# A change to a kernel

A Trainium2 kernel in Tile. Each change is traced through the code before it is run; then its result is given, and at the end why.

## The inputs

From the reference program:

~~~python
kernel_name = 'mk_seq_preln_d2_jaxref_r4_9938b0'
~~~

The reference program's inputs, by name, type and shape:

~~~text
L0_attn_x: float32 [4, 1024, 256]
L0_attn_W_qkv: float32 [256, 768]
L0_attn_W_out: float32 [256, 256]
L0_ffn_gate_w: float32 [256, 8]
L0_ffn_gate_b: float32 [8]
L0_ffn_rw1: float32 [8, 256, 512]
L0_ffn_rb1: float32 [8, 512]
L0_ffn_rw2: float32 [8, 256, 512]
L0_ffn_rb2: float32 [8, 512]
L0_ffn_rw3: float32 [8, 512, 256]
L0_ffn_rb3: float32 [8, 256]
L0_ffn_sw1: float32 [2, 256, 512]
L0_ffn_sb1: float32 [2, 512]
L0_ffn_sw2: float32 [2, 256, 512]
L0_ffn_sb2: float32 [2, 512]
L0_ffn_sw3: float32 [2, 512, 256]
L0_ffn_sb3: float32 [2, 256]
L1_attn_wq: float32 [256, 256]
L1_attn_bq: float32 [256]
L1_attn_wk: float32 [256, 256]
L1_attn_bk: float32 [256]
L1_attn_wv: float32 [256, 256]
L1_attn_bv: float32 [256]
L1_attn_wo: float32 [256, 256]
L1_attn_bo: float32 [256]
L1_attn_gamma: float32 [256]
L1_attn_beta: float32 [256]
L1_ffn_gate_w: float32 [256, 8]
L1_ffn_experts: float32 [8, 256, 256]
~~~

## The kernel

This version passes the check below. Parts that the changes do not touch are left out, as marked.

~~~python
from contextlib import ExitStack
import concourse.bass as bass
import concourse.tile as tile
from concourse import mybir
from concourse._compat import with_exitstack
from concourse.masks import make_identity
F32 = mybir.dt.float32
F32R = mybir.dt.float32r
BF16 = mybir.dt.bfloat16
I32 = mybir.dt.int32
U32 = mybir.dt.uint32
AF = mybir.ActivationFunctionType
ALU = mybir.AluOpType
AX = mybir.AxisListType
PSUM = bass.MemoryType.PSUM
P = 128
D = 256
NB = 4
S = 1024
NT = NB * S // P
UT = 4
UN = UT * P
NU = NT // UT
H = 16
DH = 16
WIN = 64
E = 8
FF = 512
NF = FF // P
CAP = S // E
EPS = 1e-5
CLIP = 1e-6
NEG = -1e30
# ... lines 34 to 67 left out
):
    nc = tc.nc
    mm = nc.tensor.matmul
    const = ctx.enter_context(tc.tile_pool(name="const", bufs=1))
    small = ctx.enter_context(tc.tile_pool(name="small", bufs=3))
    work = ctx.enter_context(tc.tile_pool(name="work", bufs=3))
    psa = ctx.enter_context(tc.tile_pool(name="psa", bufs=3, space=PSUM))
    psb = ctx.enter_context(tc.tile_pool(name="psb", bufs=1, space=PSUM))
    def two_banks():
        return psa.tile([P, 1024], F32, tag="two", name="two")
    def acc_bank():
        return psb.tile([P, 512], F32, tag="acc", name="acc")
    def misc_bank():
        return psb.tile([P, 512], F32, tag="misc", name="misc")
    def one_bank():
        turns.append(0)
        return acc_bank() if len(turns) % 2 else misc_bank()
# ... lines 85 to 88 left out
    for i in range(NT):
        xt = const.tile([P, D], F32, tag=f"x{i}", name=f"x{i}")
        nc.sync.dma_start(out=xt, in_=x_rows[i * P : (i + 1) * P, :])
        x_t.append(xt)
    ident = const.tile([P, P], F32, tag="ident", name="ident")
    make_identity(nc, ident)
    identb = const.tile([P, P], BF16, tag="identb", name="identb")
    make_identity(nc, identb)
    eps_t = const.tile([P, 1], F32, tag="eps", name="eps_t")
    nc.vector.memset(eps_t, EPS)
    dsel = const.tile([P, P], F32, tag="dsel", name="dsel")
# ... lines 100 to 103 left out
        compare_op=ALU.not_equal,
        fill=1.0,
        base=-DH,
        pattern=[[-32, 4], [0, 32]],
        channel_multiplier=1,
    )
    minus_row = const.tile([P, 1], F32, tag="minus_row", name="minus_row")
    nc.vector.tensor_reduce(minus_row, dsel, AX.X, ALU.max, negate=True)
    mv_all = const.tile([P, NT, 2], F32, tag="mv_all", name="mv_all")
    rstd_all = const.tile([P, NT], F32, tag="rstd_all", name="rstd_all")
    def note(i: int):
        st = small.tile([P, 6], F32, tag="st", name="st")
        nc.vector.bn_stats(st, x_t[i])
        nc.vector.bn_aggr(mv_all[:, i, :], st)
    def roots(i0: int, i1: int):
        std = small.tile([P, NT], F32, tag="std", name="std")
        nc.scalar.activation(std[:, i0:i1], mv_all[:, i0:i1, 1], AF.Sqrt, bias=eps_t)
        nc.vector.reciprocal(rstd_all[:, i0:i1], std[:, i0:i1])
    def normalise(*args, **kw):
        for _ in normalise_steps(*args, **kw):
            pass
    def normalise_steps(
        u: int, xnT, base: int, each=None, into=None, bank=one_bank
    ):
        for j in range(UT):
            i = u * UT + j
            xn = into(i) if into else work.tile([P, D], F32, tag="xn", name="xn")
            nc.vector.tensor_scalar(
                xn, x_t[i], mv_all[:, i, 0:1], rstd_all[:, i : i + 1], ALU.subtract, ALU.mult
            )
            if each is not None:
                each(i, xn)
            tp = bank()
            for kc in range(2):
                nc.tensor.transpose(tp[:, kc * P : (kc + 1) * P], xn[:, kc * P : (kc + 1) * P], ident)
            nc.scalar.copy(
                xnT[:, :, (i - base) * P : (i - base + 1) * P],
                tp[:, : 2 * P].rearrange("p (k t) -> p k t", k=2),
            )
            yield
    with ExitStack() as lc:
        wpool = lc.enter_context(tc.tile_pool(name="a0_w", bufs=1))
        pool = lc.enter_context(tc.tile_pool(name="a0", bufs=2))
        ST = S // P
        WK = WIN + P
        wv_t = wpool.tile([P, 2, D], F32, name="wv0_t")
# ... lines 150 to 153 left out
        with tc.tile_pool(name="a0_raw", bufs=1) as rpool:
            for n in range(2):
                w_raw = rpool.tile([P, 2, D], F32, name=f"w_raw{n}")
# ... lines 157 to 160 left out
                w_t = wpool.tile([P, 2, D], F32, name=f"wqk_t{n}")
                for kc in range(2):
                    for j in range(2):
                        half = slice(j * P, (j + 1) * P)
                        (nc.vector if j else nc.gpsimd).tensor_copy(
                            w_t[:, kc, half].rearrange("p (r g d) -> p g r d", r=4, d=DH),
                            w_raw[:, kc, half].rearrange("p (g r d) -> p g r d", r=4, d=DH),
                        )
                wqk_t.append(w_t)
        wo_t = wpool.tile([P, 2, D], F32, name="wo0_t")
        nc.scalar.dma_start(out=wo_t, in_=w_out.rearrange("(k p) e -> p k e", p=P))
        mask_q = wpool.tile([P, 2, WK], BF16, name="mask_q")
        nc.gpsimd.memset(mask_q, 0.0)
        nc.gpsimd.affine_select(
            out=mask_q, in_=mask_q, compare_op=ALU.is_ge, fill=NEG,
            base=-1, pattern=[[0, 2], [1, WK]], channel_multiplier=-1,
        )
        nc.gpsimd.affine_select(
            out=mask_q, in_=mask_q, compare_op=ALU.is_ge, fill=NEG,
            base=WIN, pattern=[[0, 2], [-1, WK]], channel_multiplier=1,
        )
        low_rows = wpool.tile([P, 1], F32, name="low_rows")
        spread = wpool.tile([P, P], F32, name="spread")
        nc.gpsimd.memset(spread, 0.0)
        nc.gpsimd.affine_select(
            out=spread.rearrange("p (r c) -> p r c", r=4)[:, :, :DH],
            in_=spread.rearrange("p (r c) -> p r c", r=4)[:, :, :DH],
            compare_op=ALU.not_equal, fill=1.0,
            base=0, pattern=[[-32, 4], [-1, DH]], channel_multiplier=1,
        )
        nc.vector.tensor_reduce(low_rows, spread, AX.X, ALU.max)
        q_buf, k_buf = [], []
        for n in range(2):
            q = wpool.tile([P, 4, S], F32, name=f"qT{n}")
            nc.gpsimd.memset(q[:, 1::2], 0.0)
            q_buf.append(q)
            k = wpool.tile([P, 4, S], F32, name=f"kT{n}")
            nc.gpsimd.memset(k[:, 1::2], 0.0)
            nc.vector.tensor_scalar(k[:, 1::2], k[:, 1::2], minus_row, None, ALU.add)
            k_buf.append(k)
        vals = {}
        def project(u: int):
            b, uu = divmod(u, S // UN)
            ahead = list(range((u + 1) * UT, (u + 4) * UT)) if u in (1, 4) else []
            xnT = pool.tile([P, 2, UN], F32, tag="xnT", name="xnT_a0")
            yield from normalise_steps(u, xnT, u * UT, bank=misc_bank)
            cols = slice(uu * UN, (uu + 1) * UN)
            q, k = q_buf[b % 2], k_buf[b % 2]
            for n in range(2):
                for j in range(2):
                    ps = two_banks()[:, :UN]
                    for kc in range(2):
                        mm(
                            ps,
                            lhsT=wqk_t[n][:, kc, j * P : (j + 1) * P],
# ... lines 216 to 219 left out
                    if n:
# ... lines 221 to 223 left out
                        high = pool.tile([P, UN], F32, tag="high", name="high")
                        nc.scalar.copy(high, ps)
                    else:
                        high = q[:, 2 * j, cols]
                        nc.scalar.activation(high, ps, AF.Copy, scale=DH**-0.5)
                    for r in range(4):
                        nc.sync.dma_start(
                            out=(k if n else q)[32 * r : 32 * r + DH, 2 * j + 1, cols],
                            in_=high[32 * r + DH : 32 * r + 32],
                        )
# ... lines 234 to 237 left out
            for jp in range(UT // 2):
                ps = two_banks()
                for jj in range(2):
                    j = 2 * jp + jj
                    for kc in range(2):
                        mm(
                            ps[:, jj * 512 : jj * 512 + D],
                            lhsT=xnT[:, kc, j * P : (j + 1) * P],
# ... lines 246 to 249 left out
                for jj in range(2):
                    v = pool.tile([P, H, 32], F32, tag="v0", name="v0", bufs=11)
# ... lines 252 to 265 left out
        def products(mask, lo: int, n: int, gp: int, left, l0: int, right, r0: int):
            scs = [two_banks(), two_banks()]
            banks = [scs[r // 2][:, (r % 2) * 512 : (r % 2) * 512 + 2 * WK] for r in range(4)]
            parts = [bk.rearrange("p (g c) -> p g c", g=2)[:, :, lo : lo + n] for bk in banks]
            if mask is not None:
                for part in parts:
                    mm(
                        part, lhsT=identb, rhs=mask[:, :, lo : lo + n], start=True, stop=False,
                        skip_group_check=True,
                    )
            rows = 32 if mask is None else DH
            for gg in range(2):
                g = 2 * gp + gg
                for r in range(4):
                    mm(
                        parts[r][:, gg, :],
                        lhsT=left[32 * r : 32 * r + rows, g, l0 : l0 + P],
                        rhs=right[32 * r : 32 * r + rows, g, r0 : r0 + n],
                        start=(mask is None and gg == 0),
                        stop=(gg == 1),
                        skip_group_check=True,
                    )
            return [
                sc.rearrange("p (r c) -> p r c", r=2)[:, :, : 2 * WK].rearrange(
                    "p r (g c) -> p r g c", g=2
                )[:, :, :, lo : lo + n]
                for sc in scs
            ]
        tops = {}
        def maxima(i: int, gp: int):
            b, t = divmod(i, ST)
            lo = 0 if t else WIN
            q, k = q_buf[b % 2], k_buf[b % 2]
            scs = products(mask_q, lo, WK - lo, gp, q, t * P, k, t * P - WIN + lo)
            if gp == 0:
                tops[i] = small.tile([P, 4, 4], F32, tag="top0", name="top0")
            for ab in range(2):
                nc.vector.tensor_reduce(
                    tops[i][:, 2 * ab : 2 * ab + 2, 2 * gp : 2 * gp + 2], scs[ab], AX.X, ALU.max
                )
        def put_maxima(i: int):
            b, t = divmod(i, ST)
            ps = misc_bank()
            nc.tensor.transpose(ps[:H, :P], tops.pop(i).rearrange("p r g -> p (r g)"), ident)
            topT = small.tile([H, P], F32, tag="topT", name="topT")
            nc.vector.tensor_copy(topT, ps[:H, :P])
            for r in range(4):
                nc.sync.dma_start(
                    out=q_buf[b % 2][32 * r + DH : 32 * r + DH + 1, :, t * P : (t + 1) * P],
                    in_=topT[4 * r : 4 * r + 4, :],
                )
        def weigh(i: int, gp: int):
            b, t = divmod(i, ST)
            n = WK if t < ST - 1 else P
            scs = products(None, 0, n, gp, k_buf[b % 2], t * P, q_buf[b % 2], t * P)
            pt = pool.tile([P, 4, 2, WK], F32, tag=f"pT{gp}", name=f"pT{gp}", bufs=3)
            for ab in range(2):
                nc.scalar.activation(pt[:, 2 * ab : 2 * ab + 2, :, :n], scs[ab], AF.Exp)
            heads = pt.rearrange("p r g c -> p (r g) c")
            nc.gpsimd.affine_select(
                out=heads[:, :, :P], in_=heads[:, :, :P], compare_op=ALU.is_ge, fill=0.0,
                base=0, pattern=[[0, 8], [1, P]], channel_multiplier=-1,
            )
            nc.gpsimd.affine_select(
                out=heads[:, :, WIN:n], in_=heads[:, :, WIN:n], compare_op=ALU.is_ge, fill=0.0,
                base=-1, pattern=[[0, 8], [-1, n - WIN]], channel_multiplier=1,
            )
            return pt
        def sums(i: int, gp: int, pt, before, oT_ps):
            for gg in range(2):
                g = 2 * gp + gg
                for r in range(4):
                    mm(
                        oT_ps[32 * r : 32 * r + 32, g * P : (g + 1) * P],
                        lhsT=vals[i][:, 4 * g + r, :],
                        rhs=pt[:, r, gg, :P],
                        start=True,
                        stop=(before is None),
                        skip_group_check=True,
                    )
                if before is None:
                    continue
                for r in range(4):
                    mm(
                        oT_ps[32 * r : 32 * r + 32, g * P : g * P + WIN],
                        lhsT=vals[i - 1][:, 4 * g + r, :],
                        rhs=before[:, r, gg, P:],
                        start=False,
                        stop=True,
                        skip_group_check=True,
                    )
        def put_out(i: int, oT):
# ... lines 358 to 361 left out
            rec = small.tile([P, H, 1], F32, tag="rec0", name="rec0")
            nc.vector.reciprocal(rec[:, :, 0], by_head[:, :, DH])
            c = pool.tile([P, D], F32, tag="ctx", name="ctx0")
# ... lines 365 to 374 left out
            cT = pool.tile([P, 2, P], F32, tag="cT", name="cT0")
# ... lines 376 to 382 left out
        AHEAD = 3
        outs, between = [], []
        def some(n: int):
            for _ in range(n):
                jobs = outs or between
                if jobs and next(jobs[0], jobs) is jobs:
                    jobs.pop(0)
# ... lines 390 to 404 left out
        for i in range(NT + 1):
# ... lines 406 to 430 left out
            if i:
                oT = work.tile([P, 512], F32, tag="oT", name="oT0", bufs=2)
# ... lines 433 to 437 left out
    def paced(ins, other):
        tc.add_manual_dep(
            ins,
            other.name,
            mybir.DependencyInfo(mybir.DependencyClass.Sync, mybir.DependencyReason.DATA),
            reason="pace",
        )
    fc = ctx.enter_context(ExitStack())
    fpool = fc.enter_context(tc.tile_pool(name="f1_w", bufs=1))
    fdram = fc.enter_context(tc.tile_pool(name="f1_d", bufs=1, space=bass.MemoryType.DRAM))
    GB = 2
    GE = GB * E
    TB = S // P
    GT = GB * TB
    gw1 = fpool.tile([P, 2, E], F32, name="gw1")
    nc.sync.dma_start(out=gw1, in_=gate1_w.rearrange("(k p) e -> p k e", p=P))
    expert_no_i = fpool.tile([P, E], I32, name="expert_no_i")
    nc.gpsimd.iota(expert_no_i, pattern=[[1, E]], base=0, channel_multiplier=0)
    expert_no = fpool.tile([P, 1, E], F32, name="expert_no")
    nc.vector.tensor_copy(expert_no[:, 0, :], expert_no_i)
    first_slot = fpool.tile([P, 1, E], F32, name="first_slot")
    nc.vector.tensor_scalar(first_slot, expert_no, float(CAP), -1.0, ALU.mult, ALU.add)
    place1_i = fpool.tile([P, 1], I32, name="place1_i")
    nc.gpsimd.iota(place1_i, pattern=[[0, 1]], base=1, channel_multiplier=1)
    place1 = fpool.tile([P, 1], F32, name="place1")
    nc.vector.tensor_copy(place1, place1_i)
    gates = fpool.tile([P, NT, E], F32, name="gates")
    xn_d = [fdram.tile([S, D], F32, name=f"xn_d{b}") for b in range(NB)]
    y_d = [fdram.tile([E * CAP + 1, D], F32, name=f"y_d{b}") for b in range(NB)]
    rank_d = [fdram.tile([S * E, 1], F32, name=f"rank_d{b}") for b in range(GB)]
    none = fpool.tile([P, S * E // P], F32, name="none")
# ... lines 469 to 475 left out
    ones1 = fpool.tile([P, P], F32, name="ones1")
    nc.gpsimd.memset(ones1, 1.0)
    ffn0 = ExitStack()
    with ExitStack() as lc:
        wpool = ffn0.enter_context(tc.tile_pool(name="f0_w", bufs=1))
        spool = ffn0.enter_context(tc.tile_pool(name="f0_s", bufs=2))
        pool = ffn0.enter_context(tc.tile_pool(name="f0", bufs=2))
        f0pool = pool
        SPARE = 4
        kept = ExitStack()
        kpool = kept.enter_context(tc.tile_pool(name="f0_k", bufs=1))
        xnT = wpool.tile([P, 2, NT * P], F32, name="xnT_f0")
        dram = fc.enter_context(tc.tile_pool(name="f0_d", bufs=1, space=bass.MemoryType.DRAM))
        NE = E + 2
        BT = 2 * P
        NTILE = 2 * NT + E - 1
        PAIRS = (NTILE - E - 1) // 2
        NBLK = NTILE - PAIRS
# ... lines 494 to 499 left out
        xs_d = dram.tile([NTILE * P, D], F32, name="xs_d")
        ys_d = dram.tile([NTILE * P, D], F32, name="ys_d")
        gw = wpool.tile([P, 2, E], F32, name="gw")
        nc.sync.dma_start(out=gw, in_=gate0_w.rearrange("(k p) e -> p k e", p=P))
        gb = wpool.tile([P, E], F32, name="gb")
        nc.gpsimd.dma_start(out=gb, in_=gate0_b.partition_broadcast(P))
        sb3_b = wpool.tile([P, D], F32, name="sb3_b")
        for k in range(2):
            t = pool.tile([P, D], F32, tag="yr0", name="sb3_k", bufs=7)
# ... lines 509 to 514 left out
        down_i = wpool.tile([P, E], I32, name="down_i")
        nc.gpsimd.iota(down_i, pattern=[[-1, E]], base=E, channel_multiplier=0)
        down = wpool.tile([P, 1, E], F32, name="down")
        nc.vector.tensor_copy(down[:, 0, :], down_i)
        before_m = wpool.tile([P, P], BF16, name="before_m")
# ... lines 520 to 524 left out
        ones_b = wpool.tile([P, P], BF16, name="ones_b")
        nc.gpsimd.memset(ones_b, 1.0)
        full_i = wpool.tile([P, NT], I32, name="full_i")
        nc.gpsimd.iota(full_i, pattern=[[P, NT]], base=0, channel_multiplier=0)
        full = wpool.tile([P, 1, NT], F32, name="full")
        nc.vector.tensor_copy(full[:, 0, :], full_i)
        blk_i = wpool.tile([P, NBLK], I32, name="blk_i")
# ... lines 532 to 535 left out
        blk = wpool.tile([P, NBLK, 1], F32, name="blk")
        nc.vector.tensor_copy(blk[:, :, 0], blk_i)
        number = wpool.tile([P, 1, E], F32, name="number")
        nc.vector.tensor_scalar(number, down, -1.0, float(E), ALU.mult, ALU.add)
        picked = [wpool.tile([P, NT, E], F32, name=f"picked{k}") for k in range(2)]
        weight = [fpool.tile([P, NT, 1], F32, name=f"weight{k}") for k in range(2)]
        marks = wpool.tile([P, NT, E], BF16, name="marks")
        logits = wpool.tile([P, NT, E], F32, name="logits")
# ... lines 544 to 565 left out
        def choose():
            def t2(name):
                return small.tile([P, NT, 1], F32, tag=f"{name}_g", name=name)
            def wide(a):
                return a.to_broadcast([P, NT, E])
# ... lines 571 to 574 left out
            pr = wpool.tile([P, NT, E], F32, name="pr")
# ... lines 576 to 580 left out
            for k in range(2):
                v.tensor_reduce(weight[k][:, :, 0], pr, AX.X, ALU.max)
                eq = wpool.tile([P, NT, E], F32, tag="by_expert", name=f"eq{k}")
# ... lines 584 to 591 left out
        def kept_rows(i: int):
            xn_all.append(kpool.tile([P, D], F32, name=f"xn_kept{i}"))
            return xn_all[i]
        def load_expert(epool, w1, w2, w3):
            w1_t = epool.tile([P, 2, FF], F32, tag="w1", name="w1_t")
            nc.sync.dma_start(out=w1_t, in_=w1.rearrange("(k p) f -> p k f", p=P))
            w2_t = epool.tile([P, 2, FF], F32, tag="w2", name="w2_t")
            nc.sync.dma_start(out=w2_t, in_=w2.rearrange("(k p) f -> p k f", p=P))
            w3_t = epool.tile([P, NF, D], F32, tag="w3", name="w3_t")
            nc.sync.dma_start(out=w3_t, in_=w3.rearrange("(f p) d -> p f d", p=P))
            return w1_t, w2_t, w3_t
        def shared(*args):
            for _ in shared_steps(*args):
                pass
        def shared_steps(e: int, weights, u: int):
            w1_t, w2_t, w3_t = weights
            cols = slice(u * UN, (u + 1) * UN)
            glu = f0pool.tile([P, NF, UN], F32, tag="glu", name="glu")
            for f in range(NF):
# ... lines 611 to 620 left out
                act = f0pool.tile([P, UN], F32, tag="act", name="act", bufs=3)
# ... lines 622 to 650 left out
        for n, (rb, sb) in enumerate(((rb1, sb1), (rb2, sb2))):
            b_raw = wpool.tile([NE, FF], F32, name=f"b_raw{n}")
# ... lines 653 to 655 left out
        first = load_expert(spool, sw1[0], sw2[0], sw3[0])
        zeros = wpool.tile([P, 1, D], F32, name="zeros")
# ... lines 658 to 664 left out
        for u in range(NU):
            normalise(u, xnT, 0, into=kept_rows)
            gate(u)
            if u == 0:
                for n, b_raw in enumerate(b_raws):
# ... lines 670 to 676 left out
                    bt = wpool.tile([P, NF, NE], F32, name=f"bT{n}")
# ... lines 678 to 701 left out
        pos = wpool.tile([P, NT + 1, E], F32, name="pos")
        nc.vector.tensor_copy(pos, pos_ps)
        v = nc.vector
        over = wpool.tile([P, E, NT], F32, tag="by_expert", name="over")
# ... lines 706 to 711 left out
        tiles = wpool.tile([P, 2, E], F32, name="tiles")
# ... lines 713 to 716 left out
        single = wpool.tile([P, E], F32, name="single")
# ... lines 718 to 722 left out
        for step in (1, 2, 4, 8):
            sums = wpool.tile([P, 2 * E], F32, name=f"ends{step}")
# ... lines 725 to 727 left out
        gap = wpool.tile([P, 1], F32, name="gap")
# ... lines 729 to 731 left out
        begins = wpool.tile([P, 2, E], F32, name="begins")
        v.tensor_tensor(begins.rearrange("p o e -> p (o e)"), ends, lens, ALU.subtract)
        v.tensor_scalar(begins, begins, float(P), None, ALU.mult)
        paired = wpool.tile([P, 1, E], F32, name="paired")
# ... lines 736 to 738 left out
        behind = wpool.tile([P, NT, E], F32, tag="by_expert", name="behind")
# ... lines 740 to 746 left out
        for k in range(2):
            v.tensor_tensor(picked[k], picked[k], pos[:, :NT, :], ALU.mult)
            slot_f = wpool.tile([P, NT], F32, name=f"slot_f{k}")
            v.tensor_reduce(slot_f, picked[k], AX.X, ALU.add)
            slot = fpool.tile([P, NT], I32, name=f"slot{k}")
            v.tensor_copy(slot, slot_f)
            slots.append(slot)
        ended = wpool.tile([P, NBLK, 2 * E], F32, name="ended")
# ... lines 755 to 760 left out
        owner = wpool.tile([P, NBLK, 1], F32, name="owner")
        v.tensor_reduce(owner[:, :, 0], ended, AX.X, ALU.add)
        v.tensor_scalar(owner, owner, 2.0 * E - 1.0, None, ALU.min)
        lone = wpool.tile([P, NBLK, 1], F32, name="lone")
        v.tensor_scalar(lone, owner, float(E), -float(E), ALU.is_ge, ALU.mult)
        v.tensor_tensor(owner, owner, lone, ALU.add)
        past = wpool.tile([P, NBLK, E], F32, name="past")
        owner_i = wpool.tile([P, NBLK], I32, name="owner_i")
# ... lines 769 to 776 left out
        for n in range(2):
            bb = wpool.tile([P, NF, NBLK], F32, name=f"b_blk{n}")
            for f in range(NF):
                by_e = pool.tile([P, NBLK, E], F32, tag="by_e", name="by_e", bufs=1)
# ... lines 781 to 807 left out
        epool = lc.enter_context(tc.tile_pool(name="f0_e", bufs=3))
        bpool = lc.enter_context(tc.tile_pool(name="f0_b", bufs=2))
        for t0, nt, n in order:
# ... lines 811 to 816 left out
            b3_t = bpool.tile([P, 1, D], F32, tag="b3", name="b3_t")
# ... lines 818 to 820 left out
            xb = bpool.tile([P, 2, D], F32, tag="xb", name="xb", bufs=2)
# ... lines 822 to 832 left out
            xbT = bpool.tile([P, 2, BT], F32, tag="xbT", name="xbT")
# ... lines 834 to 836 left out
            glu = pool.tile([P, NF, BT], F32, tag="glu", name="glu_b")
            fs = 512 // cols
            for f0 in range(0, NF, fs):
# ... lines 840 to 851 left out
                for ff in range(fs):
                    f = f0 + ff
                    act = pool.tile([P, BT], F32, tag="act", name="act_b", bufs=3)
# ... lines 855 to 878 left out
            yb = bpool.tile([P, 2, D], F32, tag="yb", name="yb")
# ... lines 880 to 888 left out
    def wait(n: int):
        for _ in range(n):
            yield 0
    def gate_steps(i0: int, i1: int, bank, lag: int):
        std = small.tile([P, NT], F32, tag="std", name="std")
# ... lines 894 to 898 left out
        for t in range(i0, i1):
            xn = gpool.tile([P, D], F32, tag="xng", name="xng", bufs=4)
# ... lines 901 to 908 left out
        for j in range(0, i1 - i0, 2):
# ... lines 910 to 915 left out
            xT = gpool.tile([P, 4, P], F32, tag="xTg", name="xTg")
# ... lines 917 to 939 left out
    def share_steps(g: int, bank, lag: int):
        mine = gates[:, g * GT : (g + 1) * GT, :]
        by_seq = mine.rearrange("p (b t) e -> p b t e", b=GB)
        for _ in range(8):
            part = small.tile([P, GB, E], F32, tag="part", name="part")
# ... lines 945 to 952 left out
            rc = small.tile([P, GB, 1, E], F32, tag="rc", name="rc")
            nc.vector.reciprocal(rc[:, :, 0, :], ps[:, :GE].rearrange("p (b e) -> p b e", b=GB))
            nc.vector.tensor_tensor(by_seq, by_seq, rc.to_broadcast([P, GB, TB, E]), ALU.mult)
            rsum = small.tile([P, GT, 1], F32, tag="rsum", name="rsum")
# ... lines 957 to 960 left out
    def choose_steps(g: int, bank, chosen, after):
        by_tile = gpool.tile([P, TB, GE], F32, tag="by_tile", name="by_tile", bufs=1)
# ... lines 963 to 967 left out
        cur = gpool.tile([GE, S], F32, tag="cur", name="cur")
# ... lines 969 to 976 left out
        top_v = gpool.tile([GE, CAP], F32, tag="top_v", name="top_v", bufs=1)
        top_i = gpool.tile([GE, CAP], U32, tag="top_i", name="top_i", bufs=1)
        for k in range(CAP // 8):
# ... lines 980 to 984 left out
            if k < CAP // 8 - 1:
                nxt = gpool.tile([GE, S], F32, tag="cur", name="cur")
# ... lines 987 to 991 left out
        top_f = gpool.tile([GE, CAP], F32, tag="top_f", name="top_f", bufs=1)
# ... lines 993 to 996 left out
        slot_gate = gpool.tile([P, GE], F32, tag="slot_gate", name="slot_gate", bufs=1)
        nc.vector.tensor_copy(slot_gate, ps[:, :GE])
        slot_tok = gpool.tile([P, GE], F32, tag="slot_tok", name="slot_tok", bufs=1)
        nc.vector.tensor_copy(slot_tok, ps[:, GE : 2 * GE])
        slot_row = gpool.tile([P, GE], I32, tag="slot_row", name="slot_row", bufs=1)
# ... lines 1002 to 1005 left out
    def experts_on(g: int, pool, chosen, w_all, beside=None):
        slot_gate, _, slot_row = chosen[g]
        rows = {}
        def gather(m: int):
            for n in (2 * m, 2 * m + 1):
                xg = rows[n] = pool.tile([P, D], F32, tag="xg", name="xg", bufs=6)
                nc.gpsimd.indirect_dma_start(
                    out=xg[:, :],
                    out_offset=None,
                    in_=xn_d[g * GB + n // E][:, :],
                    in_offset=bass.IndirectOffsetOnAxis(ap=slot_row[:, n : n + 1], axis=0),
                )
        def product(m: int, xgT):
# ... lines 1019 to 1028 left out
            for h in range(2):
                b, e = divmod(2 * m + h, E)
                yg = pool.tile([P, D], F32, tag="yg", name="yg", bufs=4)
# ... lines 1032 to 1039 left out
        for m in range(GE // 2 + 1):
            if m < GE // 2:
# ... lines 1042 to 1049 left out
                xgT = pool.tile([P, 4, P], F32, tag="xgT", name="xgT", bufs=3)
# ... lines 1051 to 1058 left out
    def back(g: int, rank, order: str, queue, rows):
        def t3(name):
            return gpool.tile([P, GT, E], F32, tag=name, name=name, bufs=1)
        key = t3("key")
        nc.vector.tensor_scalar(key, rank, float(E), None, ALU.mult)
        nc.vector.tensor_tensor(key, key, expert_no.to_broadcast([P, GT, E]), ALU.add)
        best = gpool.tile([P, GT, 1], F32, tag="best", name="best", bufs=1)
# ... lines 1066 to 1069 left out
        taken = gpool.tile([P, GT], F32, tag="taken", name="taken", bufs=1)
        nc.vector.tensor_scalar(taken, best[:, :, 0], E - 0.5, None, ALU.is_gt)
        src_f = gpool.tile([P, GT], F32, tag="src_f", name="src_f", bufs=1)
# ... lines 1073 to 1077 left out
        src_row = gpool.tile([P, GT], I32, tag="src_row", name="src_row", bufs=1)
        nc.vector.tensor_copy(src_row, src_f)
        for j in range(GT):
# ... lines 1081 to 1083 left out
            yr = rows.tile([P, D], F32, tag=f"yr{g}", name="yr", bufs=8)
# ... lines 1085 to 1092 left out
    def read_ranks():
        rank = gpool.tile([P, GT, E], F32, tag="rank", name="rank", bufs=1)
        for b in range(GB):
            nc.sync.dma_start(
                out=rank[:, b * TB : (b + 1) * TB, :],
                in_=rank_d[b].rearrange("(t p e) o -> p t (e o)", p=P, e=E),
            )
        return rank
    chosen = {}
    with ExitStack() as lc:
        wpool = lc.enter_context(tc.tile_pool(name="a1_w", bufs=1, side="right"))
        apool = lc.enter_context(tc.tile_pool(name="a1_e", bufs=2, side="right"))
        dram = lc.enter_context(tc.tile_pool(name="a1_d", bufs=2, space=bass.MemoryType.DRAM))
        HN = S // H
        HU = UN // HN
        NP = NT
        RING = 4
        TOGETHER = (3, 7, 11, 15, 19, 23, 27, 29, 30, 31)
        wv_t = wpool.tile([P, 2, D], F32, name="wv_t")
        nc.sync.dma_start(out=wv_t, in_=wv.rearrange("(k p) e -> p k e", p=P))
        wqk_t = []
        for n, w in enumerate((wq, wk)):
            w_raw = apool.tile([P, 2, D], F32, tag="split", name=f"w1_raw{n}")
            nc.sync.dma_start(out=w_raw, in_=w.rearrange("(k p) e -> p k e", p=P))
            w_t = wpool.tile([P, 2, D], F32, name=f"w1_t{n}")
# ... lines 1118 to 1123 left out
        b_raw = wpool.tile([4, P], F32, name="b1_raw")
# ... lines 1125 to 1131 left out
        b_col = wpool.tile([P, 4], F32, name="b1_col")
        nc.vector.tensor_copy(b_col, ps[:, :4])
        nc.vector.tensor_scalar(b_col[:, :2], b_col[:, :2], DH**-0.5, None, ALU.mult)
        bv_b = wpool.tile([P, 1, 8, DH], F32, name="bv_b")
# ... lines 1136 to 1140 left out
        HR = 4 * DH
        q_ring, k_ring, top_ring = [], [], []
        def rings(wpool, pairs: int, tops: int):
            for _ in range(pairs):
                n = len(q_ring)
                q_ring.append(wpool.tile([P, S], F32R, name=f"q_st{n}"))
                k_ring.append(wpool.tile([P, S], F32R, name=f"k_st{n}"))
            for _ in range(tops):
                st = wpool.tile([P, S], F32R, name=f"top_st{len(top_ring)}")
                nc.vector.memset(st.bitcast(F32), 0.0)
                top_ring.append(st)
        rings(wpool, 2, 1)
        minus = wpool.tile([P, P], F32R, name="minus")
# ... lines 1154 to 1158 left out
        def project(u: int):
            xnT = normed[u] = apool.tile([P, 2, UN], F32, tag="xnT", name="xnT_a1", bufs=1)
            for jp in range(UT // 2):
                xns = []
                for i in (u * UT + 2 * jp, u * UT + 2 * jp + 1):
                    xn = work.tile([P, D], F32, tag="xn", name="xn")
# ... lines 1165 to 1180 left out
            for n, w_t in enumerate(wqk_t):
# ... lines 1182 to 1191 left out
                split = apool.tile([P, 2, 2, UN], F32R, tag="split", name="split")
# ... lines 1193 to 1200 left out
                d = dram.tile([HU, 2, DH, H, HN], F32, tag=f"halves{n}", name=f"halves{n}")
# ... lines 1202 to 1209 left out
        def values(u: int):
            xnT = normed.pop(u)
            v_t = pool.tile([P, HU, 8, 32], F32, tag="v_t", name="v_t")
# ... lines 1213 to 1234 left out
        def load(p: int):
            u, i = divmod(p, UT)
            q_st, k_st = q_ring[p % RING].bitcast(F32), k_ring[p % RING].bitcast(F32)
            for hh in range(2):
# ... lines 1239 to 1241 left out
                for m in range(2):
                    row = HR * hh + 2 * DH * m
                    nc.sync.dma_start(out=q_st[row : row + 2 * DH], in_=q_d)
                    for row in (row, row + DH):
                        nc.sync.dma_start(
                            out=k_st[row : row + DH], in_=k_d[DH * m : DH * m + DH]
                        )
        def maxima(p: int, j: int, kk: int, tops):
            q_st, k_st = q_ring[p % RING], k_ring[p % RING]
            sc = two_banks().rearrange("p (h c) -> p h c", h=2)
            for hh in range(2):
                rows = slice(HR * hh, HR * hh + HR)
                mm(
                    sc[:, hh],
                    lhsT=q_st[rows, j * P : (j + 1) * P],
                    rhs=k_st[rows, kk * 512 : (kk + 1) * 512],
                    start=True,
                    stop=True,
                )
            newest["vector"] = nc.vector.tensor_reduce(tops[:, :, j, kk], sc, AX.X, ALU.max).ins
        def max_rows(p: int, tops):
            top = small.tile([P, 2 * 8], F32, tag="top", name="top")
# ... lines 1264 to 1268 left out
            split = small.tile([16, 2, P], F32R, tag="top_split", name="top_split")
# ... lines 1270 to 1273 left out
            d = dram.tile([2, 2, S], F32, tag="tops_d", name="tops_d", bufs=3)
# ... lines 1275 to 1283 left out
        def scores(p: int, k: int, rp: int):
# ... lines 1285 to 1297 left out
            pt = pool.tile([P, 1024], F32, tag="pT", name="pT", bufs=6)
            newest["scalar"] = nc.scalar.activation(pt, sc, AF.Exp).ins
            return pt
        def sums(p: int, k: int, hh: int, pts, oT_ps):
            n = 2 * p + hh
            for r in range(4):
                newest["tensor"] = mm(
                    oT_ps[32 * r : 32 * r + 32, hh * D : (hh + 1) * D],
                    lhsT=vals[n // HU][:, n % HU, k, :],
                    rhs=pts[r // 2][:, hh * 512 + (r % 2) * D : hh * 512 + (r % 2 + 1) * D],
                    start=(k == 0 and hh == 0),
                    stop=(k == 7),
                    skip_group_check=True,
                ).ins
        ys = []
        def put_out(i: int, oT):
# ... lines 1314 to 1319 left out
            rec = small.tile([P, 4, 4, 1], F32, tag="rec1", name="rec1")
            nc.vector.reciprocal(rec[:, :, :, 0], by_chunk[:, :, :, DH])
            c = pool.tile([P, D], F32, tag="ctx", name="ctx")
# ... lines 1323 to 1333 left out
            cT = pool.tile([P, 2, P], F32, tag="cT", name="cT")
# ... lines 1335 to 1339 left out
            y = pool.tile([P, D], F32, tag="y", name="y", bufs=5)
# ... lines 1341 to 1351 left out
        def finish(i0: int, ys):
            n = len(ys)
            lag = 2 if i0 + n < NT else 0
            mv = small.tile([P, 4, 2], F32, tag="mv1", name="mv1")
            for j in range(n):
                st = small.tile([P, 6], F32, tag="st", name="st")
# ... lines 1358 to 1361 left out
            std = small.tile([P, 4], F32, tag="std1", name="std1")
            nc.scalar.activation(std[:, :n], mv[:, :n, 1], AF.Sqrt, bias=eps_t)
            yield from wait(lag)
            rstd = small.tile([P, 4], F32, tag="rstd1", name="rstd1")
# ... lines 1366 to 1387 left out
        def then(f):
            f()
            yield 0
        def chose():
            aside.append(ranks())
        def ranks():
            slot_tok = chosen[0][1]
            at = gpool.tile([P, GB, E], F32, tag="at", name="at", bufs=1)
# ... lines 1396 to 1399 left out
            at_i = gpool.tile([P, GE], I32, tag="at_i", name="at_i", bufs=1)
# ... lines 1401 to 1413 left out
        AHEAD = 12
        KT = 8
        outs, projects, between, gating, sort, aside = [], [], [], [], [], []
        def step(jobs) -> int:
            while jobs:
                did = next(jobs[0], None)
                if did is not None:
                    return did
                jobs.pop(0)
            return 0
        def some(idle: bool):
            with ExitStack() as behind:
                for ins in newest.values():
                    behind.enter_context(tc.issue_after(ins))
                step(between)
                step(aside)
                if step(outs) or step(projects) or step(gating) or idle:
                    step(sort)
        def all_of(jobs):
            while jobs:
                step(jobs)
        top_parts = {}
        def maxima_step(m: int, kk: int):
            p, j = divmod(m, KT)
            if p >= NP:
                return
            if j == 0 and kk == 0:
                top_parts[p] = small.tile([P, 2, KT, 2], F32, tag="tops", name="tops")
            maxima(p, j, kk, top_parts[p])
            if j == KT - 1 and kk == 1:
                max_rows(p, top_parts.pop(p))
        pools = {"yr": f0pool}
        landing, whole = [], []
        def fetch(i: int, k: int, behind=None):
            yr = pools["yr"].tile([P, D], F32, tag="yr0", name="yr0", bufs=7)
            ga = nc.gpsimd.indirect_dma_start(
                out=yr[:, :],
                out_offset=None,
                in_=ys_d[:, :],
                in_offset=bass.IndirectOffsetOnAxis(ap=slots[k][:, i : i + 1], axis=0),
            )
            if behind is not None:
                paced(ga.ins, behind)
            landing.append((i, k, yr))
        def take(lag: int):
            while len(landing) > lag:
                i, k, yr = landing.pop(0)
                nc.vector.scalar_tensor_tensor(
                    x_t[i], yr, weight[k][:, i, :], x_t[i], ALU.mult, ALU.add
                )
                if k:
                    whole.append(i)
        def note_some():
            for i in [i for i in whole if i < UT * shared_units]:
                note(i)
                whole.remove(i)
        def fetches():
            note_some()
            yield 0
            for i, k in to_fetch:
                fetch(i, k, newest["scalar"])
                yield from wait(2)
                take(2)
                note_some()
            yield from wait(4)
            take(0)
            note_some()
            roots(3 * UT, NT)
# ... lines 1482 to 1517 left out
        gpool = fc.enter_context(tc.tile_pool(name="f1", bufs=2))
        w2pool = lc.enter_context(tc.tile_pool(name="a1_w2", bufs=1))
        pool = lc.enter_context(tc.tile_pool(name="a1", bufs=2))
        rings(w2pool, RING - 2, 1)
        wo_t = w2pool.tile([P, 2, D], F32, name="wo_t")
        nc.sync.dma_start(out=wo_t, in_=wo.rearrange("(k p) e -> p k e", p=P))
        rows_b = []
        for n, a in enumerate((gamma, beta, bo)):
            t = w2pool.tile([P, D], F32, name=f"rows_b{n}")
# ... lines 1527 to 1536 left out
        before, oT_ps = None, None
        for s in range(NP * KT + 1):
# ... lines 1539 to 1560 left out
            if k == 0 and s:
                oT = work.tile([P, 4, 2, HN], F32, tag="oT", name="oT1", bufs=2)
# ... lines 1563 to 1571 left out
    with ExitStack() as lc:
        wpool = lc.enter_context(tc.tile_pool(name="f2_w", bufs=1))
        pool = lc.enter_context(tc.tile_pool(name="f2", bufs=2))
        w_all = wpool.tile([P, E, 2, D], F32, name="w_all")
        nc.sync.dma_start(out=w_all, in_=experts.rearrange("e (k p) f -> p e k f", p=P))
        place_i = wpool.tile([P, S], I32, name="place_i")
        nc.gpsimd.iota(place_i, pattern=[[1, S]], base=0, channel_multiplier=0)
        place = wpool.tile([P, S], F32, name="place")
        nc.gpsimd.tensor_copy(place, place_i)
        slot_i = wpool.tile([P, GE], I32, name="slot_i")
        nc.gpsimd.iota(slot_i, pattern=[[0, GE]], base=1, channel_multiplier=1)
        slot_col = wpool.tile([P, GE, GE], BF16, name="slot_col")
# ... lines 1584 to 1587 left out
        def run(job):
            for _ in job:
                pass
# ... lines 1591 to 1600 left out
        def hot_rows(e: int):
            slot_tok = chosen[1][1]
            for n in (2 * e, 2 * e + 1):
                hot = pool.tile([P, S], BF16, tag="hot", name="hot", bufs=3)
# ... lines 1605 to 1614 left out
        rankT = wpool.tile([GE, S], F32, name="rankT")
# ... lines 1616 to 1621 left out
        rank = gpool.tile([P, GT, E], F32, tag="rank", name="rank", bufs=1)
        nc.scalar.copy(rank.rearrange("p n e -> p (n e)"), ps[:, : GT * E])
        back(1, rank, "tb", nc.sync, pool)
_INS = [
# ... lines 1626 to 1633 left out
_OUTS = [((NB, S, D), "float32")]
def kernel(**inputs):
# ... lines 1636 to 1642 left out
    for name in _INS:
        a = _np.ascontiguousarray(inputs[name])
        arrays[f"in_{name}_dram"] = a
        args.append(nc.dram_tensor(f"in_{name}_dram", a.shape, _mybir.dt.from_np(a.dtype), kind="ExternalInput").ap())
    for i, (shape, dtype) in enumerate(_OUTS):
        dt = _mybir.dt.from_np(_np.dtype(dtype))
        args.append(nc.dram_tensor(f"out_{i}_dram", shape, dt, kind="ExternalOutput").ap())
# ... lines 1650 to 1655 left out
~~~

## The check

Each version is built for the chip and then run in the instruction-level simulator with its race detector on. The run must end, and the outputs must be finite and agree with the reference within bounds. A version can fail by a data race, a semaphore race, a deadlock, NaN or inf, wrong values, a read of memory that it has not written, or a refusal by the build. The simulator fills memory that was never written with NaN and refuses most reads of bytes that still belong to an earlier tile. Tile gives a tile its slot at its first write; tiles of one tag take their slots in the order in which the code first writes them, while other ready work may be reordered; a deadlock over slots is found when the kernel is built.

## Change 1, to the kernel above

~~~diff
--- before.py
+++ after.py
@@ -169,16 +169,15 @@
                 wqk_t.append(w_t)
         wo_t = wpool.tile([P, 2, D], F32, name="wo0_t")
         nc.scalar.dma_start(out=wo_t, in_=w_out.rearrange("(k p) e -> p k e", p=P))
-        mask_q = wpool.tile([P, 2, WK], BF16, name="mask_q")
+        mask_q = wpool.tile([P, 1, P], F32, name="mask_q")
         nc.gpsimd.memset(mask_q, 0.0)
-        nc.gpsimd.affine_select(
-            out=mask_q, in_=mask_q, compare_op=ALU.is_ge, fill=NEG,
-            base=-1, pattern=[[0, 2], [1, WK]], channel_multiplier=-1,
-        )
-        nc.gpsimd.affine_select(
-            out=mask_q, in_=mask_q, compare_op=ALU.is_ge, fill=NEG,
-            base=WIN, pattern=[[0, 2], [-1, WK]], channel_multiplier=1,
-        )
+        for h in range(2):
+            for base, sign in ((-1, 1), (WIN, -1)):
+                rows = slice(WIN * h, WIN * h + WIN)
+                nc.gpsimd.affine_select(
+                    out=mask_q[rows], in_=mask_q[rows], compare_op=ALU.is_ge, fill=NEG,
+                    base=base, pattern=[[0, 1], [sign, P]], channel_multiplier=-sign,
+                )
         low_rows = wpool.tile([P, 1], F32, name="low_rows")
         spread = wpool.tile([P, P], F32, name="spread")
         nc.gpsimd.memset(spread, 0.0)
@@ -263,46 +262,64 @@
                 for t in ahead:
                     note(t)
                 roots((u + 1) * UT, (u + 4) * UT)
-        def products(mask, lo: int, n: int, gp: int, left, l0: int, right, r0: int):
+        def products(n: int, gp: int, i: int):
+            b, t = divmod(i, ST)
             scs = [two_banks(), two_banks()]
-            banks = [scs[r // 2][:, (r % 2) * 512 : (r % 2) * 512 + 2 * WK] for r in range(4)]
-            parts = [bk.rearrange("p (g c) -> p g c", g=2)[:, :, lo : lo + n] for bk in banks]
-            if mask is not None:
-                for part in parts:
-                    mm(
-                        part, lhsT=identb, rhs=mask[:, :, lo : lo + n], start=True, stop=False,
-                        skip_group_check=True,
-                    )
-            rows = 32 if mask is None else DH
             for gg in range(2):
                 g = 2 * gp + gg
                 for r in range(4):
+                    rows = slice(32 * r, 32 * r + 32)
+                    c = (r % 2) * 512 + gg * WK
                     mm(
-                        parts[r][:, gg, :],
-                        lhsT=left[32 * r : 32 * r + rows, g, l0 : l0 + P],
-                        rhs=right[32 * r : 32 * r + rows, g, r0 : r0 + n],
-                        start=(mask is None and gg == 0),
+                        scs[r // 2][:, c : c + n],
+                        lhsT=k_buf[b % 2][rows, g, t * P : t * P + P],
+                        rhs=q_buf[b % 2][rows, g, t * P : t * P + n],
+                        start=(gg == 0),
                         stop=(gg == 1),
                         skip_group_check=True,
                     )
             return [
                 sc.rearrange("p (r c) -> p r c", r=2)[:, :, : 2 * WK].rearrange(
                     "p r (g c) -> p r g c", g=2
-                )[:, :, :, lo : lo + n]
+                )[:, :, :, :n]
                 for sc in scs
             ]
         tops = {}
         def maxima(i: int, gp: int):
             b, t = divmod(i, ST)
-            lo = 0 if t else WIN
             q, k = q_buf[b % 2], k_buf[b % 2]
-            scs = products(mask_q, lo, WK - lo, gp, q, t * P, k, t * P - WIN + lo)
+            scs = [two_banks(), two_banks()]
+            for gg in range(2):
+                g = 2 * gp + gg
+                for h in range(2):
+                    first = (t - 1) * P + WIN * (h + 1)
+                    for r in range(4):
+                        bank = scs[r // 2][WIN * h : WIN * h + WIN]
+                        c = (r % 2) * 512 + gg * P
+                        for c0, n, key in (
+                            [(c, P, first)] if first >= 0 else [(c, WIN, 0), (c + WIN, WIN, 0)]
+                        ):
+                            mm(
+                                bank[:, c0 : c0 + n],
+                                lhsT=q[32 * r : 32 * r + DH, g, t * P + WIN * h : t * P + WIN * h + WIN],
+                                rhs=k[32 * r : 32 * r + DH, g, key : key + n],
+                                start=(gg == 0 and c0 == c),
+                                stop=(gg == 1),
+                                skip_group_check=True,
+                            )
             if gp == 0:
                 tops[i] = small.tile([P, 4, 4], F32, tag="top0", name="top0")
+            masked = pool.tile([P, 4, 2, P], F32, tag="masked", name="masked")
             for ab in range(2):
-                nc.vector.tensor_reduce(
-                    tops[i][:, 2 * ab : 2 * ab + 2, 2 * gp : 2 * gp + 2], scs[ab], AX.X, ALU.max
-                )
+                nc.vector.tensor_tensor(
+                    masked[:, 2 * ab : 2 * ab + 2],
+                    scs[ab].rearrange("p (r c) -> p r c", r=2)[:, :, : 2 * P].rearrange(
+                        "p r (g c) -> p r g c", g=2
+                    ),
+                    mask_q.rearrange("p (o g) c -> p o g c", o=1).to_broadcast([P, 2, 2, P]),
+                    ALU.add,
+                )
+            nc.vector.tensor_reduce(tops[i][:, :, 2 * gp : 2 * gp + 2], masked, AX.X, ALU.max)
         def put_maxima(i: int):
             b, t = divmod(i, ST)
             ps = misc_bank()
@@ -317,7 +334,7 @@
         def weigh(i: int, gp: int):
             b, t = divmod(i, ST)
             n = WK if t < ST - 1 else P
-            scs = products(None, 0, n, gp, k_buf[b % 2], t * P, q_buf[b % 2], t * P)
+            scs = products(n, gp, i)
             pt = pool.tile([P, 4, 2, WK], F32, tag=f"pT{gp}", name=f"pT{gp}", bufs=3)
             for ab in range(2):
                 nc.scalar.activation(pt[:, 2 * ab : 2 * ab + 2, :, :n], scs[ab], AF.Exp)
~~~

### Trace

1. The hunks, in order.
- Hunk 1: `mask_q` goes from [128, 2, 192] BF16 to [128, 1, 128] F32. It gets one memset and four `affine_select`s on GpSimd, two per half of 64 partitions.
- Hunk 2a: `products` loses its mask path and serves only `weigh`, with column `c = (r % 2) * 512 + gg * WK`. It takes two tiles of tag "two".
- Hunk 2b: `maxima` issues its own matmuls (K = 16, M = 64, N = 128 or 64) into two "two" tiles. A new SBUF tile `masked` [128, 4, 2, 128] F32 sits in pool `a0`. Two `tensor_tensor` adds and one `tensor_reduce` write `tops[i]`.
- Hunk 3: `weigh` calls `products(n, gp, i)`.

2. `products` against the old `mask is None` path. Old: rows 32, lo = 0, `parts[r][:, gg, :]` = bank columns gg*192 to gg*192+n, left = k at t*128, right = q at t*128, `start=(gg == 0)`. New: identical rows, columns, operands and flags. With t = 7, n = 128 and q columns 896:1024 stay inside S. `ST` is bound before the definition. The path is unchanged.

3. Key windows in `maxima`, `first = (t - 1) * P + WIN * (h + 1)`.
- t = 0: h = 0 gives -64 (the split case), h = 1 gives 0, keys 0:128.
- t = 3: h = 0 gives 320, keys 320:448, queries 384:448; h = 1 gives 384, keys 384:512, queries 448:512.
- t = 7: h = 0 gives 832, keys 832:960; h = 1 gives 896, keys 896:1024.

All are in bounds. For local query p, column c is key (query0 - 64 + c). The old version read keys t*128-64 to t*128+128; the new reads lie inside that range, so no key is read earlier than before. Rows `32*r : 32*r + DH` are the rows the old masked path read (`rows = DH`).

4. The split case, t = 0, h = 0: `(c, WIN, 0)` and `(c + WIN, WIN, 0)`. Columns 64:128 hold keys 0:64, correct for key = c - 64. Columns 0:64 hold keys 0:64 as filler. The mask keeps p+1 <= c <= p+64, so filler columns p+1..63 survive: they hold scores of query p against keys p+1..63, which lie in its future. The maximum `tops` for the first 64 queries of each sequence can therefore exceed the true window maximum. Does this alter the result? `put_maxima` writes it into row `32*r + DH` of q, where k carries `minus_row` (-1), so `weigh` computes exp(score - top). `put_out` divides by `by_head[:, :, DH]` via `nc.vector.reciprocal(rec[:, :, 0], ...)`; numerator and denominator share one shift per query and head, which cancels. Harm arises only if a future score exceeds the window's best by about 87 or more, underflowing every fp32 exp in the window. The inputs are layer-normalised and q is scaled by `DH**-0.5`; the input scales themselves are not printed. Such a gap is unlikely. On the masked side of `weigh`, a larger top only lowers the exponent, so overflow grows no likelier.

5. Written-bits. Bank = tile r//2, half r%2; h picks quadrants 0-1 or 2-3. The Trainium skill, "PSUM — Partial Sum Buffer", states that a first matmul clears the bits over the whole bank but only on the quadrants it writes, and that a later matmul without the flag overwrites where the bit is clear. For r = 0, t = 3: (gg 0, h 0) start clears quadrants 0-1, writes 0:128; (gg 0, h 1) start clears quadrants 2-3 only, writes 0:128; (gg 1, h 0) and (gg 1, h 1) write 128:256 on clear bits. For t = 0, h = 0: `c0 == c` starts at 0:64, then 64:128 has no start and overwrites, then 128:192 and 192:256 likewise. M = 64 fills both quadrants exactly. No element is written twice, so nothing accumulates, and columns 0:256 of all four banks are written on all 128 partitions: exactly what `[:, :, : 2 * P]` reads.

6. Row tiles and banks. The same page warns that different row tiles may not write one bank at once. Row tile 32r writes only bank (r//2, r%2): r = 0 and 1 go to banks 0 and 1 of `scs[0]`, r = 2 and 3 to those of `scs[1]`. Both h halves of a bank come from the same row tile, in different column tiles on disjoint partitions, which that page permits. Output starts 0 and 64, operand starts 0/32/64/96: all at the positions that the Trainium skill, "TensorE: Matmul & The Clock Gate", allows. Each output stays within its 512-column bank. The removed mask matmuls took with them only TensorE's dependence on `mask_q` and `identb`; slot reuse remains ordered by Tile's release of the earlier tile.

7. The mask. For (base -1, sign 1): keep where c - ch - 1 >= 0. For (base 64, sign -1): keep where 64 - c + ch >= 0. If ch counts from the slice's first partition, both halves keep p+1..p+64, keys query-63..query, the window `weigh` keeps. The Trainium skill does not say whether ch is relative or absolute for a slice starting at 64. Under the absolute reading, half 1 keeps c >= p+65 for local p: keys query+1 onward, and for p = 63 none, so top is near -1e30 and `AF.Exp` gives inf. The selects in `weigh` would not remove it. An instruction given `mask_q[rows]` sees 64 channels, and the relative reading is the natural one for an operand-indexed pattern; this remains the main uncertainty. The memset covers all 128 × 128 elements before the selects; each GpSimd core touches its own partitions.

8. The adds. `tensor_tensor` takes one PSUM input, [128, 2, 2, 128], and one SBUF input broadcast from [128, 1, 1, 128]; one PSUM input is legal, and all start at partition 0. score + -1e30 is finite. ab = 0 writes `masked[:, 0:2]`, ab = 1 writes `masked[:, 2:4]`; the reduce then reads the whole tile into `tops[i][:, :, 2gp:2gp+2]`, [128, 4, 2], the same r, g layout as before. Tile orders these same-engine read-after-writes. gp = 0 and 1 together fill `tops[i]`.

9. Slots and space. `maxima` still takes two of the three "two" slots, first written in order `scs[0]` then `scs[1]`; the r loop writes `scs[1]` before `scs[0]` is complete, but `products` has that order too, and a slot frees once the earlier tile's readers finish, none of which depend on these matmuls. `masked` is produced and consumed on VectorE within one call, so two slots form no cycle. Growth is 4096 B × 2 = 8 KiB, less 256 B from `mask_q`. Visible use in this phase: x 32 KiB, q/k 64, pT 36, v0 22, xnT 8, weights 8 plus raw 4, high 4, ctx/cT 4, work about 7, constants and small about 11: roughly 200 KiB before, about 207.8 after, just under about 208. Lines left out might hold more tiles.

10. Weighing. No race, unwritten read or bank conflict was traced. The filler keys shift a maximum that cancels. The riskiest new access is the `affine_select` on `mask_q[rows]` at partition 64, closed by `channel_multiplier=-sign` under slice-relative channels; otherwise inf would appear. Space is the second risk. The forecast is a pass.

Verdict before the run: it passes the check (chance of passing: 72 in 100).

### Result

The version passed the check.

## Why change 1 passed

A near version produced NaN or inf:

~~~text
NonfiniteError: dt.float32@two_555_set:[[1024, 128], [512, 2], [1, 384]]_acted has 32768 nonfinite elements, 33.33333333333333%
~~~

From that version to this one:

~~~diff
--- before.py
+++ after.py
@@ -173,6 +173,6 @@
         nc.gpsimd.memset(mask_q, 0.0)
         for h in range(2):
-            for base, sign in ((WIN * h - 1, 1), (WIN - WIN * h, -1)):
-                rows = slice(0, P) if h == 0 else slice(WIN, P)
+            for base, sign in ((-1, 1), (WIN, -1)):
+                rows = slice(WIN * h, WIN * h + WIN)
                 nc.gpsimd.affine_select(
                     out=mask_q[rows], in_=mask_q[rows], compare_op=ALU.is_ge, fill=NEG,
~~~

The most fragile place is the mask for partitions 64 to 127. In `maxima` each half `h` reads its own 128 keys from `first` (except t = 0, h = 0, which reads keys 0:64 twice), so local query p needs columns p+1..p+64 in both halves. `rows = slice(WIN * h, WIN * h + WIN)` with bases `(-1, 1), (WIN, -1)` gives that band, provided channels count from the slice's start. The rule comes from the code: every query row must keep an unmasked column, because `weigh` takes exp(score − top).

The near version ran its `h == 0` selects over `slice(0, P)`, leaving only c ≥ p+65 in the upper half. Its `h = 1` select with base 0 then kept c ≤ channel. No column meets both, whether channels count from 0 or from 64, so top was about -1e30 for queries 64 to 127 and `AF.Exp` overflowed.

The count agrees. The operand holds 128 × 2 × 384 = 98304 elements, and 64 of every 192 query columns are bad: 32768, one third. The instruction is likely the `AF.Exp` in `weigh`.

The pass shows slice-relative counting in the simulator, since absolute counting would mask partition 127 completely. Which holds on the chip was not run.

The trace in hindsight. Step 7 decided it, though its relative reading was a guess. The pass settles that for the simulator; the near version fails under either reading and settles nothing there.

One phrase in step 7 is false: "each GpSimd core touches its own partitions". Cores count from the operand's start, so the selects on partitions 64 to 127 run on cores 0 to 3, over bytes that cores 4 to 7 memset. Tile's dependency tracking has to order them; the race detector reported nothing.

Step 4 rested on unprinted input scales and the partly left-out `put_out`; step 9 on left-out tiles and call order. The pass settles the filler keys for these inputs, and space and slots for this build.

To carry over. When a mask is built by successive in-place `affine_select`s on partition slices, intersect all the selects that cover each partition, counting channels from each slice's start. Check that the first and last row of every slice keep a column before a row maximum from that mask feeds an exp.
